# A change to a kernel

A Trainium2 kernel in raw Bass for eight cores. Each change is traced through the code before it is run; then its result is given, and at the end why.

## The inputs

From the reference program:

~~~python
kernel_name = 'mk_flamingo_gated_d1_seqx_r8_4e82dc'
~~~

The reference program's inputs, by name, type and shape, before any split over the cores:

~~~text
x: float32 [128, 64, 128]
ctx_1024: float32 [128, 64, 128]
mask_BxS2_bf1: bool [128, 64]
g_xattn: float32 [1]
g_ffn: float32 [1]
L0_xattn_gm: float32 [128]
L0_xattn_bm: float32 [128]
L0_xattn_gl: float32 [128]
L0_xattn_bl: float32 [128]
L0_xattn_Wq: float32 [128, 1024]
L0_xattn_Wk: float32 [128, 1024]
L0_xattn_Wv: float32 [128, 1024]
L0_xattn_Wo: float32 [1024, 128]
L0_ffn_U1: float32 [128, 32]
L0_ffn_V1: float32 [32, 512]
L0_ffn_b1: float32 [512]
L0_ffn_U2: float32 [512, 32]
L0_ffn_V2: float32 [32, 128]
L0_ffn_b2: float32 [128]
~~~

## The kernel

This version passes the check below. Parts that the changes do not touch are left out, as marked.

~~~python
from contextlib import ExitStack
import numpy as np
import concourse.bass as bass
from concourse import mybir
F32 = mybir.dt.float32
F32R = mybir.dt.float32r
BF16 = mybir.dt.bfloat16
U8 = mybir.dt.uint8
ALU = mybir.AluOpType
ACT = mybir.ActivationFunctionType
AX_X = mybir.AxisListType.X
NCORES = 8
P = 128
EPS = 1e-5
MASKED = 3.0e38
WARMING = 15
KEPT_WARM = 3
THIRDS = 3
FIRST = 1
GM, BM, GL, BL, G_XATTN, G_FFN, B1 = 0, 1, 2, 3, 4, 5, 6
GAMMA, BETA, B2 = 0, 1, 2
def flamingo_gated_block(
# ... lines 23 to 36 left out
):
    NG, _, GB, D = kv_in.shape
    NB = NG * GB
    F = mask.shape[0] // NB
    Q = P - F
    KV = F + Q
    NC = 2 * wqkT.shape[3]
    H = 2 * NC
    DH = P // 2
    R3, DFF = v1.shape
    FC, RANK = u2.shape[1:]
    GT = GB * Q
    TG = GT // P
    HB = NC // 2
    W2 = H * Q // 2
    SCALE = float(DH) ** -0.5
    N_COLS, N_ROWS = cols.shape[1], rows.shape[1]
    assert D == P and Q == DH and W2 == 512 and 2 * GT == 512 and FC == 4 and NG == 4 and TG == 2
    assert R3 == THIRDS * RANK and FC * RANK == P
    def wait(eng, sem, count):
        if count > 0:
            eng.wait_ge(sem, count)
    with ExitStack() as stack:
        def sb(name, shape, dt=F32):
            return stack.enter_context(nc.sbuf_tensor(name, shape, dt))
        def sem(name):
            return stack.enter_context(nc.semaphore(name))
# ... lines 64 to 82 left out
        u_lo = sb("u_lo", [P, 2, H, GB, Q], F32R)
        yT = sb("yT", [P, GT])
        v1_stack = sb("v1_stack", [R3, DFF], F32R)
        u1_sb = sb("u1_sb", [P, R3])
        u1_hi = sb("u1_hi", [P, R3], F32R)
        u1_lo = sb("u1_lo", [P, R3], F32R)
        u2_sb = sb("u2_sb", [P, FC, RANK])
        v2_sb = sb("v2_sb", [P, D])
        ident = sb("ident", [P, P])
# ... lines 92 to 111 left out
        rsum = sb("rsum", [P, 2, NC])
        v1_sb = w_qk[0:R3, 1, 0:FC, :].rearrange("p c d -> p (c d)")
        gelu = w_qk[:, :, :, :].rearrange("p a (c t) d -> p a c (t d)", c=FC)
        xhat = w_vo[:, 0, :, :]
        x1_b2 = w_vo[:, 1, :, :]
        pt_first = x1[:, :, :].rearrange("p t d -> p (t d)")
        fin = raw[:, 0:NB // 2, :]
        ones = tT[:, 1, 0, 0:4, :].rearrange("p h q -> p (h q)").bitcast(BF16)
        xT_hi = a_lo[:, 0:2 * TG, :].rearrange("p (e t) d -> p e (t d)", e=2)
        xT_lo = a_lo[:, 2 * TG:4 * TG, :].rearrange("p (e t) d -> p e (t d)", e=2)
        r_stack = a_lo[0:R3, 4 * TG:6 * TG, :].rearrange("p (e t) d -> p e (t d)", e=2)
        b_sum = (raw[:, NB // 2:NB // 2 + 4, :], raw[:, NB // 2 + 4:NB // 2 + 8, :], kv[:, 1, :, :], kvT[:, 0, :, :])
        u_last = tT[:, 0, :, :, :].rearrange("p b h q -> p (b h q)").rearrange("p (h b q) -> p h b q", h=H, b=GB)
        s_sb = kv[:, 0, :, :].rearrange("p (e t) d -> p e (t d)", e=2)
        r_mid, r_end = slice(RANK, 2 * RANK), slice(2 * RANK, R3)
        def of_unit(tile, n):
            return tile[:, 4 * n:4 * (n + 1), :]
        def tiles_of(i):
            first = TG * i if i < NG - 1 else TG * (NG - 1) + i - (NG - 1)
            return range(first, first + (TG if i < NG - 1 else 1))
        def in_pair(i):
            first = tiles_of(i)[0] % TG
            return min(i, NG - 1) % 2, slice(first, first + len(tiles_of(i)))
        def by_head(bank):
            return bank[:, :].rearrange("p (c d) -> p c d", d=D)
        bank = [stack.enter_context(nc.psum_tensor(f"bank{n}", [P, 512], F32)) for n in range(8)]
        sc_bank, tr_bank, u_bank, t_bank, y_bank = bank[0:2], bank[2:4], bank[4:6], bank[6], bank[7]
        FOLD_A = bank[0:4]
        T0_BANKS = [bank[n] for n in (4, 5, 6, 7)]
        T0_ON_ACT = (0, 2, 4, 5, 6)
        KVT_BANKS = [t_bank, tr_bank[0], y_bank, t_bank]
        FOLD_B = [bank[n] for n in (4, 5, 7, 5)]
        XT_BANKS = [t_bank, t_bank, t_bank, y_bank, y_bank]
        YN_BANKS = [t_bank, t_bank, y_bank]
        Y_LAST = bank[0:2]
        H_BANKS = [(bank[n], bank[n + 1]) for n in (2, 2, 2, 0)]
        s_bank = bank[4]
        O_BANKS = [bank[n] for n in (5, 5, 5, 5, 6)]
        raw_in = [sem(f"raw_in{n}") for n in range(3)]
        wqk_in = [sem(f"wqk_in{n}") for n in range(2)]
        wvo_in = sem("wvo_in")
        cols_in = sem("cols_in")
        rows_in = sem("rows_in")
        mask_in = sem("mask_in")
        ffn_w_in = sem("ffn_w_in")
        x_in_done = sem("x_in_done")
        ones_done = sem("ones_done")
        ident_zero = sem("ident_zero")
        ident_done = sem("ident_done")
        var_consts = sem("var_consts")
        gates_done = sem("gates_done")
# ... lines 163 to 204 left out
        y_last_done = sem("y_last_done")
        x1_done = sem("x1_done")
        x1_stats = sem("x1_stats")
        x1_mean_var = sem("x1_mean_var")
# ... lines 209 to 214 left out
        xT_hi_done = sem("xT_hi_done")
        xT_lo_done = sem("xT_lo_done")
        ffn_hi_done = sem("ffn_hi_done")
        ffn_lo_done = sem("ffn_lo_done")
        r_done = sem("r_done")
        r_hi_done = sem("r_hi_done")
        r_lo_done = sem("r_lo_done")
        h_done = sem("h_done")
        s_done = sem("s_done")
        s_out = sem("s_out")
        gelu_done = sem("gelu_done")
# ... lines 226 to 228 left out
        RAW_OF = (0, 1, 2, 2)
        block = stack.enter_context(nc.Block())
        @block.sync
        def _(sp):
            sp.dma_start(raw[:, 0:GB, :], kv_in[0]).then_inc(raw_in[0], 16)
            sp.dma_start(col[:, :], cols).then_inc(cols_in, 16)
            sp.dma_start(w_qk[:, :, NC // 2:NC, :], wqkT[1]).then_inc(wqk_in[1], 16)
            sp.dma_start(raw[:, GB:2 * GB, :], kv_in[1]).then_inc(raw_in[1], 16)
            for i, w in enumerate((wvT, wo)):
                sp.dma_start(w_vo[:, i, :, :], w).then_inc(wvo_in, 16)
            sp.dma_start(raw[:, 2 * GB:NB, :].rearrange("p (g b) d -> p g b d", b=GB),
                         kv_in[2:NG].rearrange("g p b d -> p g b d")).then_inc(raw_in[2], 16)
            sp.wait_ge(fold_a, 4)
            for dst, src in ((u1_sb[:, :], u1), (v1_sb, v1), (u2_sb[:, :, :], u2), (v2_sb[:, :], v2)):
                sp.dma_start(dst, src).then_inc(ffn_w_in, 16)
            sp.wait_ge(u_done, 2 * FIRST)
            sp.dma_start(x1[:, :, :], x_in).then_inc(x_in_done, 16)
            for i in range(NG + 1):
                tiles = slice(tiles_of(i)[0], tiles_of(i)[-1] + 1)
                sp.wait_ge(fin_done, i + 1)
                sp.dma_start(out[:, tiles, :], fin[:, tiles, :]).then_inc(stored, 16)
            sp.wait_ge(stored, 16 * (NG + 1))
        @block.tensor
        def _(pe):
            def split3(dst, w_hi, w_lo, m_hi, m_lo, first=True, last=True):
                pe.matmul(dst, w_hi, m_hi, start=first, stop=False)
                pe.matmul(dst, w_hi, m_lo, start=False, stop=False)
                return pe.matmul(dst, w_lo, m_hi, start=False, stop=last)
            def fold(dst, n, j, left, right):
                c, rows_of = 4 * (n // 2) + j, slice(DH * (n % 2), DH * (n % 2 + 1))
                return pe.matmul(dst[:, j * P:(j + 1) * P], left[rows_of, c, :], right[rows_of, c, :],
                                 start=True, stop=True)
# ... lines 261 to 273 left out
            def t_pair(dst, g, p):
                for n in range(2):
                    h = 2 * p + n
                    mm = split3(dst[:, n * GT:(n + 1) * GT], a_hi[:, h, :], a_lo[:, h, :],
                                latT_hi[:, g % 2, :, :].rearrange("p b q -> p (b q)"),
                                latT_lo[:, g % 2, :, :].rearrange("p b q -> p (b q)"))
                return mm
            def t_first(p):
                if p == 0:
                    pe.wait_ge(latT_lo_done, 1)
                if p % 2 == 0:
                    pe.wait_ge(a_lo_done, p // 2 + 1)
                if p == 2:
                    pe.wait_ge(kvT_out, 2)
                elif p >= 4:
                    pe.wait_ge(t0_out_act if p % 2 == 0 else t0_out_dve, (p - 4) // 2 + 1)
                t_pair(T0_BANKS[p % 4], 0, p).then_inc(t0_done, 1)
            def scores(s, h):
                g, k = s // GB, s % GB
                if g == 0:
                    if k == 0:
                        pe.wait_ge(t0_out_act, 2 if h == 0 else len(T0_ON_ACT))
                        pe.wait_ge(t0_out_dve, 2 if h == 0 else NC - len(T0_ON_ACT))
                elif k == 0 and h == 0:
                    pe.wait_ge(t_out, NC * g)
                wait(pe, exp_done, 2 * (s - 1) + h + 1)
                for n in range(HB):
                    c = HB * h + n
# ... lines 302 to 305 left out
            def t_beside(g, p):
                if p == 0:
                    pe.wait_ge(latT_lo_done, g + 1)
                    if g == 1:
                        pe.wait_ge(t0_out_act, len(T0_ON_ACT))
                    elif g == 2:
                        pe.wait_ge(t_out, NC)
                    else:
                        pe.wait_ge(kvT_out, 2 * g + 2)
                else:
                    pe.wait_ge(t_out, NC * (g - 1) + p)
                    if p == NC - 2:
                        wait(pe, x1_done, g - 2)
                t_pair(t_bank, g, p).then_inc(t_done, 1)
            def u_half(s, h):
                e, b = s // GB % 2, s % GB
                if s == 0 and h == 0:
                    pe.wait_ge(kv_done, 1)
                elif h == 0 and (s == FIRST or b == 0):
                    pe.wait_ge(kv_lo_done, s // GB + 1)
                pe.wait_ge(pT_lo_done, 2 * s + h + 1)
                if s == 0:
                    pe.wait_ge(b_lo_done, 4 if h else 1)
                wait(pe, u_lo_done if s <= NB - GB else u_hi_done, 2 * (s - 1) + h + 1)
                half = slice(h * W2, (h + 1) * W2)
                if s < FIRST:
                    mm = pe.matmul(u_bank[h][:, :], kv[:, 0, b, :], pt_first[:, half], start=True, stop=True)
                else:
                    mm = split3(u_bank[h][:, :], kv_hi[:, e, b, :], kv_lo[:, e, b, :], pt_hi[:, half], pt_lo[:, half])
                mm.then_inc(u_done, 1)
            def p_transposes(s, h):
                if s == 0 and h == 0:
                    pe.wait_ge(kvT_out, 4)
                wait(pe, pT_lo_done, 2 * (s - 1) + h + 1)
                pe.wait_ge(probs_done, 2 * s + h + 1)
                for n in range(HB):
                    mm = pe.transpose(tr_bank[h][:, n * P:(n + 1) * P], probs[:, s % 2, HB * h + n, :], ident[:, :])
                mm.then_inc(pT_done, 1)
            def y_quarter(g, c):
                if c == 0:
                    wait(pe, yT_out, g)
                    if g == 0:
                        pe.wait_ge(b_lo_done, 4)
                        pe.wait_ge(kvT_out, 6)
                pe.wait_ge(u_lo_done, 2 * GB * (g + 1) - (1 if c < 2 else 0))
                for h in range(H // 4 * c, H // 4 * (c + 1)):
                    mm = split3(y_bank[:, 0:GT], b_hi[:, h, :], b_lo[:, h, :],
                                u_hi[:, g % 2, h, :, :].rearrange("p b q -> p (b q)"),
                                u_lo[:, g % 2, h, :, :].rearrange("p b q -> p (b q)"),
# ... lines 355 to 357 left out
            def y_transposes(g):
                pe.wait_ge(yT_out, g + 1)
                if g == 0:
                    pe.wait_ge(t_out, NC * (g + 2) + 6)
                elif g == 1:
                    pe.wait_ge(xT_lo_done, 1)
                for t in range(TG):
                    mm = pe.transpose(YN_BANKS[g][:, t * P:(t + 1) * P], yT[:, t * P:(t + 1) * P], ident[:, :])
                mm.then_inc(y_nat, 1)
            def y_last(t, n):
                pe.wait_ge(u_hi_done, 2 * (NB - GB + 2 * (t + 1)) - 1 + n)
                if n == 0:
                    pe.wait_ge(exp_done, 2 * NB - 1 + t)
                    pe.wait_ge(b_sum_done, 4)
                for h in range(H // 2 * n, H // 2 * (n + 1)):
                    mm = pe.matmul(Y_LAST[t][:, 0:D],
                                   u_last[:, h, 2 * t:2 * t + 2, :].rearrange("p b q -> p (b q)"), b_sum[h // 4][:, h % 4, :],
                                   start=(h == 0), stop=(h == H - 1))
                if n == 1:
                    mm.then_inc(y_last_done, 1)
            def x_transposes(i):
                pe.wait_ge(xhat_done, i + 1)
                if i == 0:
                    pe.wait_ge(t_out, NC * (NG - 1))
                elif i < NG - 1:
                    pe.wait_ge(r_lo_done, i)
                elif i == NG:
                    pe.wait_ge(xT_lo_done, NG)
                for tile in tiles_of(i):
                    t = tile % TG
                    mm = pe.transpose(XT_BANKS[i][:, t * P:(t + 1) * P], xhat[:, tile, :], ident[:, :])
                mm.then_inc(xT_done, 1)
            def r_product(g):
                if g == 0:
                    pe.wait_ge(ffn_lo_done, 2)
                    pe.wait_ge(x1_done, 2)
                pe.wait_ge(xT_lo_done, g + 1 if g < NG - 1 else NG + 1)
                split3(XT_BANKS[g][0:R3, GT:2 * GT], u1_hi[:, :], u1_lo[:, :], xT_hi[:, g % 2, :],
                       xT_lo[:, g % 2, :]).then_inc(r_done, 1)
            def h_half(g, n):
                if n == 0:
                    pe.wait_ge(r_lo_done, g + 1)
                if g == 0:
                    pe.wait_ge(pT_lo_done, 2 * NB - 1 + n)
                elif g == 3:
                    pe.wait_ge(x1_done, NG + n)
                else:
                    pe.wait_ge(gelu_done, FC * (g - 1) + 2 * (n + 1))
                for i in range(2):
                    c = slice((2 * n + i) * P, (2 * n + i + 1) * P)
                    mm = pe.matmul(H_BANKS[g][n][:, i * GT:(i + 1) * GT], v1_stack[:, c], r_stack[:, g % 2, :],
                                   start=True, stop=True)
                mm.then_inc(h_done, 1)
            def s_product(g):
                pe.wait_ge(gelu_done, FC * (g + 1))
                if g == 0:
                    pe.wait_ge(u_hi_done, 2 * NB - 1)
                else:
                    pe.wait_ge(s_out, g)
                for c in range(FC):
                    mm = pe.matmul(s_bank[c * RANK:(c + 1) * RANK, 0:GT], u2_sb[:, c, :], gelu[:, g % 2, c, :],
                                   start=True, stop=True)
                mm.then_inc(s_done, 1)
            def ffn_out(i):
                pe.wait_ge(s_out, i + 1)
                if i == 0:
                    pe.wait_ge(u_hi_done, 2 * NB)
                elif i < NG:
                    pe.wait_ge(fin_done, i)
                for tile in tiles_of(i):
                    t = tile % TG
                    mm = pe.matmul(O_BANKS[i][:, t * P:(t + 1) * P], s_sb[:, in_pair(i)[0], t * P:(t + 1) * P],
                                   v2_sb[:, :], start=True, stop=True)
                mm.then_inc(o_done, 1)
            def b_fold(m):
                if m == 0:
                    pe.wait_ge(wvo_in, 32)
                    pe.wait_ge(t0_out_act, 4)
                else:
                    pe.wait_ge(b_lo_done, 2)
                    pe.wait_ge(t0_out_dve, NC - len(T0_ON_ACT))
                for j in range(4):
                    for n in (2 * m, 2 * m + 1):
                        mm = fold(FOLD_B[n], n, j, w_vo[:, 0, :, :], w_vo[:, 1, :, :])
                        if j == 3:
                            mm.then_inc(fold_b, 1)
            def a_fold(m):
                pe.wait_ge(wqk_in[m], 16)
                for j in range(4):
                    for n in (2 * m, 2 * m + 1):
                        mm = fold(FOLD_A[n], n, j, w_qk[:, 0, :, :], w_qk[:, 1, :, :])
                        if j == 3:
                            mm.then_inc(fold_a, 1)
            def keep_warm(n):
                for _ in range(n):
                    pe.matmul(y_bank[:, :], ones[:, 0:P], ones[:, :], start=True, stop=True)
            pe.wait_ge(ones_done, 1)
            keep_warm(18)
# ... lines 456 to 589 left out
            y_quarter(2, 1)
            r_product(0)
            u_half(12, 0)
            u_half(12, 1)
# ... lines 594 to 608 left out
            y_last(0, 1)
            r_product(1)
            y_transposes(2)
            u_half(15, 0)
            u_half(15, 1)
            h_half(0, 0)
            y_last(1, 0)
            h_half(0, 1)
            y_last(1, 1)
            h_half(1, 0)
            x_transposes(2)
            x_transposes(3)
            s_product(0)
            h_half(1, 1)
            r_product(2)
            x_transposes(4)
            ffn_out(0)
            r_product(3)
            h_half(2, 0)
            h_half(2, 1)
            s_product(1)
            h_half(3, 0)
            h_half(3, 1)
            ffn_out(1)
            s_product(2)
            s_product(3)
            ffn_out(2)
            ffn_out(3)
            ffn_out(4)
        @block.scalar
        def _(act):
            def kvT_rows(g):
                return KVT_BANKS[g][:, :].rearrange("p (b f) -> p b f", b=GB)
            def latents(g):
                e = g % 2
                wait(act, scores_done, 2 * GB * (g - 1))
                if g == 0:
                    act.wait_ge(cols_in, 16)
                act.wait_ge(kvT_done, g + 1)
                act.activation(latT_hi[:, e, :, :], kvT_rows(g)[:, :, F:KV], ACT.Identity, scale=col[:, GL:GL + 1],
                               bias=col[:, BL:BL + 1]).then_inc(latT_hi_done, 1)
                act.activation(kvT[:, e, :, F:KV], kvT_rows(g)[:, :, F:KV], ACT.Identity, scale=col[:, GL:GL + 1],
                               bias=col[:, BL:BL + 1]).then_inc(kvT_out, 1)
            def context(g):
                act.activation(kvT[:, g % 2, :, 0:F], kvT_rows(g)[:, :, 0:F], ACT.Identity, scale=col[:, GM:GM + 1],
                               bias=col[:, BM:BM + 1]).then_inc(kvT_out, 1)
            def a_hi_part(n):
                act.wait_ge(fold_a, n + 1)
                act.activation(of_unit(a_hi, n), by_head(FOLD_A[n]), ACT.Copy, scale=SCALE).then_inc(a_hi_done, 1)
            def t_to_sbuf(src, e, p):
                return act.activation(tT[:, e, :, 2 * p:2 * p + 2, :].rearrange("p b h q -> p h b q"),
                                      src[:, :].rearrange("p (h b q) -> p h b q", h=2, b=GB), ACT.Copy)
            def t_first(p):
                act.wait_ge(t0_done, p + 1)
                t_to_sbuf(T0_BANKS[p % 4], 0, p).then_inc(t0_out_act, 1)
            def t_beside(g, p):
                if p == 0:
                    wait(act, scores_done, 2 * GB * (g - 1))
                act.wait_ge(t_done, NC * (g - 1) + p + 1)
                t_to_sbuf(t_bank, g % 2, p).then_inc(t_out, 1)
            def exp_half(s, h):
                e = s % 2
                act.wait_ge(max_done, 2 * s + h + 1)
                wait(act, pT_done, 2 * (s - 2) + h + 1)
                for n in range(HB):
                    c = HB * h + n
                    mm = act.activation(probs[:, e, c, :], sc_bank[h][:, n * P:(n + 1) * P], ACT.Exp,
                                        bias=neg_max[:, e, c:c + 1], accum_out=sums[:, e, c:c + 1])
                mm.then_inc(exp_done, 1)
            def pt_hi_half(s, h):
                wait(act, u_done, 2 * (s - 1) + h + 1)
                act.wait_ge(pT_done, 2 * s + h + 1)
                act.activation(pt_hi[:, h * W2:(h + 1) * W2], tr_bank[h][:, :], ACT.Copy).then_inc(pT_hi_done, 1)
            def u_hi_half(s, h):
                if s == 2 * GB and h == 0:
                    act.wait_ge(y_done, 1)
                if s == NB - GB and h == 0:
                    act.wait_ge(scores_done, 2 * (NB - GB))
                act.wait_ge(u_done, 2 * s + h + 1)
                heads = slice(H // 2 * h, H // 2 * (h + 1))
                dst = u_hi[:, s // GB % 2, heads, s % GB, :] if s < NB - GB else u_last[:, heads, s % GB, :]
                act.activation(dst, u_bank[h][:, :].rearrange("p (h q) -> p h q", q=Q), ACT.Copy).then_inc(u_hi_done, 1)
            def y_to_sbuf(g):
                act.wait_ge(y_done, g + 1)
                wait(act, y_nat, g)
                act.activation(yT[:, :], y_bank[:, 0:GT], ACT.Copy).then_inc(yT_out, 1)
            def b_hi_part(n):
                act.wait_ge(fold_b, n + 1)
                act.activation(of_unit(b_hi, n), by_head(FOLD_B[n]), ACT.Copy).then_inc(b_hi_done, 1)
            def xT_hi_part(i):
                e, t = in_pair(i)
                cols_of = slice(t.start * P, t.stop * P)
                act.wait_ge(xT_done, i + 1)
                act.activation(xT_hi[:, e, cols_of], XT_BANKS[i][:, cols_of], ACT.Copy).then_inc(xT_hi_done, 1)
            def r_hi_part(g):
                act.wait_ge(r_done, g + 1)
                act.activation(r_stack[:, g % 2, :], XT_BANKS[g][0:R3, GT:2 * GT], ACT.Copy).then_inc(r_hi_done, 1)
            def load_exp_table():
                act.wait_ge(half_done, 1)
                act.activation(gelu_table[:, :], minus_half[:, 0:1], ACT.Tanh)
            def gates():
                act.wait_ge(cols_in, 16)
                act.activation(tanh_g[:, :], col[:, G_XATTN:G_FFN + 1], ACT.Tanh).then_inc(gates_done, 1)
            def load_gelu_table():
                act.activation(gelu_table[:, :], tanh_g[:, 0:1], ACT.Gelu_apprx_tanh)
            def gelu_chunk(g, c):
                if c % 2 == 0:
                    act.wait_ge(h_done, 2 * g + c // 2 + 1)
                if c == 0:
                    wait(act, s_done, g - 1)
                act.activation(gelu[:, g % 2, c, :], H_BANKS[g][c // 2][:, (c % 2) * GT:(c % 2 + 1) * GT],
                               ACT.Gelu_apprx_tanh, bias=col[:, B1 + c:B1 + c + 1]).then_inc(gelu_done, 1)
            act.dma_start(w_qk[:, :, 0:NC // 2, :], wqkT[0]).then_inc(wqk_in[0], 16)
            act.dma_start(mask_u8[:, :, :].rearrange("p b f -> p (b f)"),
                          mask.partition_broadcast(P)).then_inc(mask_in, 16)
            act.dma_start(row[:, :, :], rows).then_inc(rows_in, 16)
            load_exp_table()
            a_hi_part(0)
            latents(0)
            a_hi_part(1)
            a_hi_part(2)
            gates()
            a_hi_part(3)
            context(0)
            t_first(0)
            t_first(2)
# ... lines 735 to 853 left out
            pt_hi_half(13, 1)
            r_hi_part(0)
            u_hi_half(12, 0)
            u_hi_half(12, 1)
# ... lines 858 to 869 left out
            u_hi_half(15, 0)
            r_hi_part(1)
            u_hi_half(15, 1)
            load_gelu_table()
            gelu_chunk(0, 0)
            gelu_chunk(0, 1)
            gelu_chunk(0, 2)
            gelu_chunk(0, 3)
            gelu_chunk(1, 0)
            xT_hi_part(2)
            xT_hi_part(3)
            gelu_chunk(1, 1)
            gelu_chunk(1, 2)
            r_hi_part(2)
            xT_hi_part(4)
            gelu_chunk(1, 3)
            r_hi_part(3)
            gelu_chunk(2, 0)
            gelu_chunk(2, 1)
            gelu_chunk(2, 2)
            gelu_chunk(2, 3)
            gelu_chunk(3, 0)
            gelu_chunk(3, 1)
            gelu_chunk(3, 2)
            gelu_chunk(3, 3)
        @block.vector
        def _(dve):
            def statistics(g):
                dve.wait_ge(raw_in[RAW_OF[g]], 16)
                for b in range(GB):
                    mm = dve.bn_stats(kv_st[:, g % 2, b, :], raw[:, GB * g + b, :])
                mm.then_inc(ln_stats, 1)
            def mean_var(g):
                dve.wait_ge(ln_stats, g + 1)
                for b in range(GB):
                    mm = dve.bn_aggr(kv_mv[:, g % 2, b, :], kv_st[:, g % 2, b, :])
                mm.then_inc(ln_mean_var, 1)
            def variance(g):
                dve.wait_ge(ln_mean_var, g + 1)
                dve.tensor_scalar(kv_w[:, g % 2, :], kv_mv[:, g % 2, :, 1], var_mul[:, 0:1], var_add[:, 0:1],
                                  ALU.mult, ALU.add).then_inc(ln_var, 1)
            def standardise(g):
                e = g % 2
                dve.wait_ge(ln_rstd, g + 1)
                for b in range(GB):
                    mm = dve.tensor_scalar(raw[:, GB * g + b, :], raw[:, GB * g + b, :], kv_mv[:, e, b, 0:1],
                                           kv_r[:, e, b:b + 1], ALU.subtract, ALU.mult)
                mm.then_inc(z_done, 1)
            def lat_lo(g):
                dve.wait_ge(kvT_out, 2 * g + 1)
                dve.tensor_tensor(latT_lo[:, g % 2, :, :], kvT[:, g % 2, :, F:KV], latT_hi[:, g % 2, :, :].bitcast(F32),
                                  ALU.subtract).then_inc(latT_lo_done, 1)
            def a_lo_part(n):
                dve.wait_ge(a_hi_done, n + 1)
                dve.scalar_tensor_tensor(of_unit(a_lo, n), by_head(FOLD_A[n]), SCALE, of_unit(a_hi, n).bitcast(F32),
                                         ALU.mult, ALU.subtract).then_inc(a_lo_done, 1)
            def b_lo_part(n):
                dve.wait_ge(b_hi_done, n + 1)
                dve.tensor_tensor(of_unit(b_lo, n), by_head(FOLD_B[n]), of_unit(b_hi, n).bitcast(F32),
                                  ALU.subtract).then_inc(b_lo_done, 1)
            def t_first(p):
                dve.wait_ge(t0_done, p + 1)
                dve.tensor_copy(tT[:, 0, :, 2 * p:2 * p + 2, :].rearrange("p b h q -> p h b q"),
                                T0_BANKS[p % 4][:, :].rearrange("p (h b q) -> p h b q", h=2, b=GB)
                                ).then_inc(t0_out_dve, 1)
            def mask_half(s, h):
                if s == 0:
                    dve.wait_ge(mask_done, 1)
                dve.wait_ge(scores_done, 2 * s + h + 1)
                v = sc_bank[h][:, :].rearrange("p (n f) -> p n f", n=HB)[:, :, 0:F]
                dve.tensor_tensor(v, v, mask_add[:, s, :].unsqueeze(1).to_broadcast([P, HB, F]),
                                  ALU.add).then_inc(masked, 1)
            def max_half(s, h):
                dve.wait_ge(masked, 2 * s + h + 1)
                dve.tensor_reduce(neg_max[:, s % 2, HB * h:HB * (h + 1)],
                                  sc_bank[h][:, :].rearrange("p (n f) -> p n f", n=HB), AX_X, ALU.max,
                                  negate=True).then_inc(max_done, 1)
            def rsum_half(s, h):
                dve.wait_ge(exp_done, 2 * s + h + 1)
                half = slice(HB * h, HB * (h + 1))
                dve.reciprocal(rsum[:, s % 2, half], sums[:, s % 2, half]).then_inc(rsum_done, 1)
            def pt_half(s, h):
                wait(dve, u_done, 2 * (s - 1) + h + 1)
                dve.wait_ge(pT_done, 2 * s + h + 1)
                dve.tensor_copy(pt_first[:, h * W2:(h + 1) * W2], tr_bank[h][:, :]).then_inc(pT_lo_done, 1)
            def pt_lo_half(s, h):
                half = slice(h * W2, (h + 1) * W2)
                dve.wait_ge(pT_hi_done, 2 * (s - FIRST) + h + 1)
                dve.tensor_tensor(pt_lo[:, half], tr_bank[h][:, :], pt_hi[:, half].bitcast(F32),
                                  ALU.subtract).then_inc(pT_lo_done, 1)
            def u_lo_half(s, h):
                e, b, heads = s // GB % 2, s % GB, slice(H // 2 * h, H // 2 * (h + 1))
                dve.wait_ge(u_hi_done, 2 * s + h + 1)
                dve.tensor_tensor(u_lo[:, e, heads, b, :], u_bank[h][:, :].rearrange("p (h q) -> p h q", q=Q),
                                  u_hi[:, e, heads, b, :].bitcast(F32), ALU.subtract).then_inc(u_lo_done, 1)
            def add_attention(i):
                tiles = slice(tiles_of(i)[0], tiles_of(i)[-1] + 1)
                if i < NG - 1:
                    dve.wait_ge(y_nat, i + 1)
                    y = YN_BANKS[i][:, 0:GT]
                else:
                    dve.wait_ge(y_last_done, i - (NG - 1) + 1)
                    y = Y_LAST[i - (NG - 1)][:, 0:D]
                if i == 0:
                    dve.wait_ge(x_in_done, 16)
                    dve.wait_ge(gates_done, 1)
                dve.scalar_tensor_tensor(x1[:, tiles, :], y.rearrange("p (t d) -> p t d", d=D), tanh_g[:, 0:1],
                                         x1[:, tiles, :], ALU.mult, ALU.add).then_inc(x1_done, 1)
            def x1_statistics(i):
                dve.wait_ge(x1_done, i + 1)
                for tile in tiles_of(i):
                    mm = dve.bn_stats(x1_st[:, in_pair(i)[0], tile % TG, :], x1[:, tile, :])
                mm.then_inc(x1_stats, 1)
            def x1_mean(i):
                dve.wait_ge(x1_stats, i + 1)
                for tile in tiles_of(i):
                    e = in_pair(i)[0]
                    mm = dve.bn_aggr(x1_mv[:, e, tile % TG, :], x1_st[:, e, tile % TG, :])
                mm.then_inc(x1_mean_var, 1)
            def x1_variance(i):
                e, t = in_pair(i)
                dve.wait_ge(x1_mean_var, i + 1)
                dve.tensor_scalar(x1_w[:, e, t], x1_mv[:, e, t, 1], EPS, None, ALU.add).then_inc(x1_var, 1)
            def x1_normalised(i):
                dve.wait_ge(x1_rstd, i + 1)
                for tile in tiles_of(i):
                    e, t = in_pair(i)[0], tile % TG
                    mm = dve.tensor_scalar(xhat[:, tile, :], x1[:, tile, :], x1_mv[:, e, t, 0:1],
                                           x1_r[:, e, t:t + 1], ALU.subtract, ALU.mult)
                mm.then_inc(xhat_done, 1)
            def xT_lo_part(i):
                e, t = in_pair(i)
                cols_of = slice(t.start * P, t.stop * P)
                dve.wait_ge(xT_hi_done, i + 1)
                dve.tensor_tensor(xT_lo[:, e, cols_of], XT_BANKS[i][:, cols_of], xT_hi[:, e, cols_of].bitcast(F32),
                                  ALU.subtract).then_inc(xT_lo_done, 1)
            def ffn_lo():
                dve.wait_ge(ffn_hi_done, 1)
                dve.tensor_tensor(u1_lo[:, :], u1_sb[:, :], u1_hi[:, :].bitcast(F32),
                                   ALU.subtract).then_inc(ffn_lo_done, 1)
                dve.tensor_tensor(v1_stack[r_end, :], v1_sb[r_end, :], v1_stack[r_end, :].bitcast(F32),
                                   ALU.subtract).then_inc(ffn_lo_done, 1)
            def r_lo_part(g):
                dve.wait_ge(r_hi_done, g + 1)
                dve.tensor_tensor(r_stack[r_mid, g % 2, :], XT_BANKS[g][r_mid, GT:2 * GT],
                                  r_stack[r_mid, g % 2, :].bitcast(F32), ALU.subtract).then_inc(r_lo_done, 1)
            def s_to_sbuf(i):
                e, t = in_pair(i)
                cols_of = slice(t.start * P, t.stop * P)
                dve.wait_ge(s_done, min(i, NG - 1) + 1)
                wait(dve, o_done, min(i, NG - 1) - 1)
                dve.tensor_copy(s_sb[:, e, cols_of], s_bank[:, cols_of]).then_inc(s_out, 1)
            def finish(i):
                t = in_pair(i)[1]
                tiles = slice(tiles_of(i)[0], tiles_of(i)[-1] + 1)
                dve.wait_ge(o_done, i + 1)
                dve.wait_ge(x1_b2_done, min(i, NG - 1) + 1)
                o = O_BANKS[i][:, t.start * P:t.stop * P]
                dve.scalar_tensor_tensor(fin[:, tiles, :], o.rearrange("p (t d) -> p t d", d=D), tanh_g[:, 1:2],
                                         x1_b2[:, tiles, :], ALU.mult, ALU.add).then_inc(fin_done, 1)
            dve.memset(ones[:, :], 1.0).then_inc(ones_done, 1)
            dve.memset(var_mul[0:F, :], 1.0)
            dve.memset(var_mul[F:P, :], 1.0 + EPS)
            dve.memset(var_add[0:F, :], EPS)
            dve.memset(var_add[F:P, :], EPS * EPS).then_inc(var_consts, 1)
            dve.wait_ge(var_consts, 1)
            statistics(0)
# ... lines 1037 to 1222 left out
            pt_lo_half(13, 1)
            r_lo_part(0)
            rsum_half(15, 0)
            x1_normalised(1)
# ... lines 1227 to 1237 left out
            x1_mean(3)
            r_lo_part(1)
            x1_variance(2)
            x1_variance(3)
            x1_normalised(2)
            x1_normalised(3)
            add_attention(4)
            x1_statistics(4)
            x1_mean(4)
            x1_variance(4)
            xT_lo_part(2)
            xT_lo_part(3)
            x1_normalised(4)
            s_to_sbuf(0)
            xT_lo_part(4)
            r_lo_part(2)
            finish(0)
            r_lo_part(3)
            s_to_sbuf(1)
            finish(1)
            s_to_sbuf(2)
            s_to_sbuf(3)
            s_to_sbuf(4)
            finish(2)
            finish(3)
            finish(4)
        @block.gpsimd
        def _(pool):
            def norm_half(s, h):
                pool.wait_ge(rsum_done, 2 * s + h + 1)
                v = probs[:, s % 2, HB * h:HB * (h + 1), :]
                pool.tensor_tensor(v, v, rsum[:, s % 2, HB * h:HB * (h + 1)].unsqueeze(2).to_broadcast([P, HB, KV]),
                                   ALU.mult).then_inc(probs_done, 1)
            def scale_rows(g):
                if g == 0:
                    pool.wait_ge(rows_in, 16)
                pool.wait_ge(z_done, g + 1)
                if g == 2:
                    pool.wait_ge(u_done, 2 * FIRST)
                if g >= 2:
                    pool.wait_ge(kv_lo_done, g - 1)
                pool.tensor_tensor(kv[:, g % 2, :, :], raw[:, GB * g:GB * (g + 1), :],
                                   row[:, GAMMA:GAMMA + 1, :].to_broadcast([P, GB, D]), ALU.mult).then_inc(kv_scaled, 1)
            def shift_rows(g):
                pool.wait_ge(kv_scaled, g + 1)
                pool.tensor_tensor(kv[:, g % 2, :, :], kv[:, g % 2, :, :],
                                   row[:, BETA:BETA + 1, :].to_broadcast([P, GB, D]), ALU.add).then_inc(kv_done, 1)
            def rows_hi(g):
                pool.wait_ge(kv_done, g + 1)
                wait(pool, u_done, 2 * GB * (g - 1))
                pool.tensor_copy(kv_hi[:, g % 2, :, :], kv[:, g % 2, :, :]).then_inc(kv_hi_done, 1)
            def rows_lo(g):
                pool.wait_ge(kv_hi_done, g + 1)
                pool.tensor_tensor(kv_lo[:, g % 2, :, :], kv[:, g % 2, :, :], kv_hi[:, g % 2, :, :].bitcast(F32),
                                   ALU.subtract).then_inc(kv_lo_done, 1)
            def x1_with_b2(g):
                tiles = slice(TG * g, TG * (g + 1))
                if g == 0:
                    pool.wait_ge(b2_done, 1)
                pool.wait_ge(x1_done, g + 1 if g < NG - 1 else NG + 1)
                pool.tensor_tensor(x1_b2[:, tiles, :], x1[:, tiles, :],
                                   b2_gated[:, :].unsqueeze(1).to_broadcast([P, TG, D]), ALU.add).then_inc(x1_b2_done, 1)
            def rstd(g):
                if g == 0:
                    pool.wait_ge(half_done, 1)
                pool.wait_ge(ln_var, g + 1)
                pool.tensor_tensor(kv_r[:, g % 2, :], kv_w[:, g % 2, :], minus_half[:, :], ALU.pow).then_inc(ln_rstd, 1)
            def mask_rows():
                pool.wait_ge(mask_in, 16)
                pool.tensor_scalar(mask_add[:, :, :].rearrange("p b f -> p (b f)"),
                                   mask_u8[:, :, :].rearrange("p b f -> p (b f)"), -1.0, MASKED, ALU.add,
                                   ALU.mult).then_inc(mask_done, 1)
            def b2_gate():
                pool.wait_ge(gates_done, 1)
                pool.wait_ge(rows_in, 16)
                pool.tensor_scalar(b2_gated[:, :], row[:, B2, :], tanh_g[:, 1:2], None, ALU.mult).then_inc(b2_done, 1)
            def ffn_hi():
                pool.wait_ge(ffn_w_in, 64)
                pool.tensor_copy(u1_hi[:, :], u1_sb[:, :])
                pool.tensor_copy(v1_stack[:, :], v1_sb).then_inc(ffn_hi_done, 1)
            def x1_scale(i):
                e, t = in_pair(i)
                pool.wait_ge(x1_var, i + 1)
                pool.tensor_tensor(x1_r[:, e, t], x1_w[:, e, t], minus_half[:, t], ALU.pow).then_inc(x1_rstd, 1)
            def b_sum_part(n):
                heads = slice(4 * n, 4 * (n + 1))
                if n == 0:
                    pool.wait_ge(kvT_done, NG)
                    pool.wait_ge(kv_scaled, NG)
                    pool.wait_ge(b_lo_done, 4)
                elif n == 2:
                    pool.wait_ge(kv_lo_done, NG)
                elif n == 3:
                    pool.wait_ge(scores_done, 2 * (NB - GB))
                pool.tensor_tensor(b_sum[n], b_hi[:, heads, :].bitcast(F32), b_lo[:, heads, :].bitcast(F32),
                                   ALU.add).then_inc(b_sum_done, 1)
# ... lines 1334 to 1406 left out
def kernel(x, ctx_1024, mask_BxS2_bf1, g_xattn, g_ffn, L0_xattn_gm, L0_xattn_bm, L0_xattn_gl, L0_xattn_bl,
# ... lines 1408 to 1412 left out
    B, Q, D = x.shape
    F = ctx.shape[1]
    NB = B // NCORES
    def by_pair_of_heads(w):
        return np.ascontiguousarray(np.asarray(w).reshape(-1, 2, 4, P // 2, D).transpose(1, 3, 0, 2, 4).reshape(P, -1, D))
    def in_halves(*ws):
        return np.ascontiguousarray(np.stack([by_pair_of_heads(w).reshape(P, 2, -1, D) for w in ws]).transpose(2, 1, 0, 3, 4))
    def down(v, n=P):
        return np.broadcast_to(np.asarray(v).reshape(1, -1), (n, np.asarray(v).size))
# ... lines 1422 to 1426 left out
    shared = {
# ... lines 1428 to 1430 left out
        "u1": np.tile(u1, (1, THIRDS)), "v1": np.tile(np.asarray(L0_ffn_V1), (THIRDS, 1)),
        "u2": np.ascontiguousarray(u2.reshape(-1, P, u2.shape[1]).transpose(1, 0, 2)),
        "v2": np.tile(np.asarray(L0_ffn_V2), (u2.shape[0] // P, 1)),
# ... lines 1434 to 1445 left out
    args = [nc.dram_tensor(n, maps[0][n].shape, mybir.dt.from_np(maps[0][n].dtype), kind="ExternalInput").ap()
            for n in names]
    out = nc.dram_tensor("out", maps[0]["x_in"].shape, F32, kind="ExternalOutput").ap()
# ... lines 1449 to 1452 left out
~~~

## The check

Each version is built for the chip and then run in the instruction-level simulator with its race detector on. The run must end, and the outputs must be finite and agree with the reference within bounds. A version can fail by a data race, a semaphore race, a deadlock, NaN or inf, wrong values, a read of memory that it has not written, or a refusal by the build. The simulator fills memory that was never written with NaN and refuses most reads of bytes that still belong to an earlier tile. The race detector takes semaphore waits and drains, with what follows from them, as order. Queue order serves between TensorE's matmuls and transposes, except in the row-tile case below; on another engine it does not order a compute instruction's write after an earlier compute instruction's read, whatever the distance. It also counts as data races, when nothing orders them, two engines on one PSUM bank and 32-partition quadrant, reads included; two matmuls from different row tiles of one tiling mode into one bank and quadrant; and two Pool instructions in which different Q7 cores both read or both write the same 16 partitions, the cores being counted from each operand's start partition. A wait on an engine's compute instruction covers its earlier compute instructions. Most reads of SBUF or PSUM bytes last written under another tensor's name are refused, padding included.

## Change 1, to the kernel above

~~~diff
--- before.py
+++ after.py
@@ -132,6 +132,15 @@
         def in_pair(i):
             first = tiles_of(i)[0] % TG
             return min(i, NG - 1) % 2, slice(first, first + len(tiles_of(i)))
+        def cols_of(i):
+            t = in_pair(i)[1]
+            return slice(t.start * P, t.stop * P)
+        def r_cols(i):
+            return slice(GT + cols_of(i).start, GT + cols_of(i).stop)
+        def h_cols(i, c):
+            n = c % 2 if i < NG - 1 else c
+            width = len(tiles_of(i)) * P
+            return slice(n * width, (n + 1) * width)
         def by_head(bank):
             return bank[:, :].rearrange("p (c d) -> p c d", d=D)
         bank = [stack.enter_context(nc.psum_tensor(f"bank{n}", [P, 512], F32)) for n in range(8)]
@@ -141,10 +150,10 @@
         T0_ON_ACT = (0, 2, 4, 5, 6)
         KVT_BANKS = [t_bank, tr_bank[0], y_bank, t_bank]
         FOLD_B = [bank[n] for n in (4, 5, 7, 5)]
-        XT_BANKS = [t_bank, t_bank, t_bank, y_bank, y_bank]
+        XT_BANKS = [t_bank, t_bank, t_bank, y_bank, bank[1]]
         YN_BANKS = [t_bank, t_bank, y_bank]
         Y_LAST = bank[0:2]
-        H_BANKS = [(bank[n], bank[n + 1]) for n in (2, 2, 2, 0)]
+        H_BANKS = [(bank[2], bank[3])] * 3 + [(bank[0],) * 2, (y_bank,) * 2]
         s_bank = bank[4]
         O_BANKS = [bank[n] for n in (5, 5, 5, 5, 6)]
         raw_in = [sem(f"raw_in{n}") for n in range(3)]
@@ -381,42 +390,40 @@
                     pe.wait_ge(t_out, NC * (NG - 1))
                 elif i < NG - 1:
                     pe.wait_ge(r_lo_done, i)
-                elif i == NG:
-                    pe.wait_ge(xT_lo_done, NG)
                 for tile in tiles_of(i):
                     t = tile % TG
                     mm = pe.transpose(XT_BANKS[i][:, t * P:(t + 1) * P], xhat[:, tile, :], ident[:, :])
                 mm.then_inc(xT_done, 1)
-            def r_product(g):
-                if g == 0:
+            def r_product(i):
+                if i == 0:
                     pe.wait_ge(ffn_lo_done, 2)
                     pe.wait_ge(x1_done, 2)
-                pe.wait_ge(xT_lo_done, g + 1 if g < NG - 1 else NG + 1)
-                split3(XT_BANKS[g][0:R3, GT:2 * GT], u1_hi[:, :], u1_lo[:, :], xT_hi[:, g % 2, :],
-                       xT_lo[:, g % 2, :]).then_inc(r_done, 1)
-            def h_half(g, n):
+                e, part = in_pair(i)[0], cols_of(i)
+                pe.wait_ge(xT_lo_done, i + 1)
+                split3(XT_BANKS[i][0:R3, r_cols(i)], u1_hi[:, :], u1_lo[:, :], xT_hi[:, e, part],
+                       xT_lo[:, e, part]).then_inc(r_done, 1)
+            def h_half(i, n):
                 if n == 0:
-                    pe.wait_ge(r_lo_done, g + 1)
-                if g == 0:
+                    pe.wait_ge(r_lo_done, i + 1)
+                if i == 0:
                     pe.wait_ge(pT_lo_done, 2 * NB - 1 + n)
-                elif g == 3:
-                    pe.wait_ge(x1_done, NG + n)
+                elif i < NG - 1:
+                    pe.wait_ge(gelu_done, FC * (i - 1) + 2 * (n + 1))
                 else:
-                    pe.wait_ge(gelu_done, FC * (g - 1) + 2 * (n + 1))
-                for i in range(2):
-                    c = slice((2 * n + i) * P, (2 * n + i + 1) * P)
-                    mm = pe.matmul(H_BANKS[g][n][:, i * GT:(i + 1) * GT], v1_stack[:, c], r_stack[:, g % 2, :],
-                                   start=True, stop=True)
+                    pe.wait_ge(x1_done, i + 1)
+                for c in (2 * n, 2 * n + 1):
+                    mm = pe.matmul(H_BANKS[i][n][:, h_cols(i, c)], v1_stack[:, c * P:(c + 1) * P],
+                                   r_stack[:, in_pair(i)[0], cols_of(i)], start=True, stop=True)
                 mm.then_inc(h_done, 1)
-            def s_product(g):
-                pe.wait_ge(gelu_done, FC * (g + 1))
-                if g == 0:
+            def s_product(i):
+                pe.wait_ge(gelu_done, FC * (i + 1))
+                if i == 0:
                     pe.wait_ge(u_hi_done, 2 * NB - 1)
                 else:
-                    pe.wait_ge(s_out, g)
+                    pe.wait_ge(s_out, i)
                 for c in range(FC):
-                    mm = pe.matmul(s_bank[c * RANK:(c + 1) * RANK, 0:GT], u2_sb[:, c, :], gelu[:, g % 2, c, :],
-                                   start=True, stop=True)
+                    mm = pe.matmul(s_bank[c * RANK:(c + 1) * RANK, cols_of(i)], u2_sb[:, c, :],
+                                   gelu[:, in_pair(i)[0], c, cols_of(i)], start=True, stop=True)
                 mm.then_inc(s_done, 1)
             def ffn_out(i):
                 pe.wait_ge(s_out, i + 1)
@@ -625,15 +632,19 @@
             ffn_out(0)
             r_product(3)
             h_half(2, 0)
+            r_product(4)
             h_half(2, 1)
             s_product(1)
             h_half(3, 0)
             h_half(3, 1)
             ffn_out(1)
             s_product(2)
+            h_half(4, 0)
+            h_half(4, 1)
             s_product(3)
             ffn_out(2)
             ffn_out(3)
+            s_product(4)
             ffn_out(4)
         @block.scalar
         def _(act):
@@ -696,13 +707,13 @@
                 act.wait_ge(fold_b, n + 1)
                 act.activation(of_unit(b_hi, n), by_head(FOLD_B[n]), ACT.Copy).then_inc(b_hi_done, 1)
             def xT_hi_part(i):
-                e, t = in_pair(i)
-                cols_of = slice(t.start * P, t.stop * P)
+                e = in_pair(i)[0]
                 act.wait_ge(xT_done, i + 1)
-                act.activation(xT_hi[:, e, cols_of], XT_BANKS[i][:, cols_of], ACT.Copy).then_inc(xT_hi_done, 1)
-            def r_hi_part(g):
-                act.wait_ge(r_done, g + 1)
-                act.activation(r_stack[:, g % 2, :], XT_BANKS[g][0:R3, GT:2 * GT], ACT.Copy).then_inc(r_hi_done, 1)
+                act.activation(xT_hi[:, e, cols_of(i)], XT_BANKS[i][:, cols_of(i)], ACT.Copy).then_inc(xT_hi_done, 1)
+            def r_hi_part(i):
+                act.wait_ge(r_done, i + 1)
+                act.activation(r_stack[:, in_pair(i)[0], cols_of(i)], XT_BANKS[i][0:R3, r_cols(i)],
+                               ACT.Copy).then_inc(r_hi_done, 1)
             def load_exp_table():
                 act.wait_ge(half_done, 1)
                 act.activation(gelu_table[:, :], minus_half[:, 0:1], ACT.Tanh)
@@ -711,12 +722,14 @@
                 act.activation(tanh_g[:, :], col[:, G_XATTN:G_FFN + 1], ACT.Tanh).then_inc(gates_done, 1)
             def load_gelu_table():
                 act.activation(gelu_table[:, :], tanh_g[:, 0:1], ACT.Gelu_apprx_tanh)
-            def gelu_chunk(g, c):
-                if c % 2 == 0:
-                    act.wait_ge(h_done, 2 * g + c // 2 + 1)
+            def gelu_chunk(i, c):
+                if i < NG - 1 and c % 2 == 0:
+                    act.wait_ge(h_done, 2 * i + c // 2 + 1)
+                elif c == 0:
+                    act.wait_ge(h_done, 2 * i + 2)
                 if c == 0:
-                    wait(act, s_done, g - 1)
-                act.activation(gelu[:, g % 2, c, :], H_BANKS[g][c // 2][:, (c % 2) * GT:(c % 2 + 1) * GT],
+                    wait(act, s_done, min(i, NG - 1) - 1)
+                act.activation(gelu[:, in_pair(i)[0], c, cols_of(i)], H_BANKS[i][c // 2][:, h_cols(i, c)],
                                ACT.Gelu_apprx_tanh, bias=col[:, B1 + c:B1 + c + 1]).then_inc(gelu_done, 1)
             act.dma_start(w_qk[:, :, 0:NC // 2, :], wqkT[0]).then_inc(wqk_in[0], 16)
             act.dma_start(mask_u8[:, :, :].rearrange("p b f -> p (b f)"),
@@ -886,12 +899,17 @@
             r_hi_part(3)
             gelu_chunk(2, 0)
             gelu_chunk(2, 1)
+            r_hi_part(4)
             gelu_chunk(2, 2)
             gelu_chunk(2, 3)
             gelu_chunk(3, 0)
             gelu_chunk(3, 1)
             gelu_chunk(3, 2)
             gelu_chunk(3, 3)
+            gelu_chunk(4, 0)
+            gelu_chunk(4, 1)
+            gelu_chunk(4, 2)
+            gelu_chunk(4, 3)
         @block.vector
         def _(dve):
             def statistics(g):
@@ -998,10 +1016,9 @@
                                            x1_r[:, e, t:t + 1], ALU.subtract, ALU.mult)
                 mm.then_inc(xhat_done, 1)
             def xT_lo_part(i):
-                e, t = in_pair(i)
-                cols_of = slice(t.start * P, t.stop * P)
+                e, part = in_pair(i)[0], cols_of(i)
                 dve.wait_ge(xT_hi_done, i + 1)
-                dve.tensor_tensor(xT_lo[:, e, cols_of], XT_BANKS[i][:, cols_of], xT_hi[:, e, cols_of].bitcast(F32),
+                dve.tensor_tensor(xT_lo[:, e, part], XT_BANKS[i][:, part], xT_hi[:, e, part].bitcast(F32),
                                   ALU.subtract).then_inc(xT_lo_done, 1)
             def ffn_lo():
                 dve.wait_ge(ffn_hi_done, 1)
@@ -1009,16 +1026,15 @@
                                    ALU.subtract).then_inc(ffn_lo_done, 1)
                 dve.tensor_tensor(v1_stack[r_end, :], v1_sb[r_end, :], v1_stack[r_end, :].bitcast(F32),
                                    ALU.subtract).then_inc(ffn_lo_done, 1)
-            def r_lo_part(g):
-                dve.wait_ge(r_hi_done, g + 1)
-                dve.tensor_tensor(r_stack[r_mid, g % 2, :], XT_BANKS[g][r_mid, GT:2 * GT],
-                                  r_stack[r_mid, g % 2, :].bitcast(F32), ALU.subtract).then_inc(r_lo_done, 1)
+            def r_lo_part(i):
+                e, part = in_pair(i)[0], cols_of(i)
+                dve.wait_ge(r_hi_done, i + 1)
+                dve.tensor_tensor(r_stack[r_mid, e, part], XT_BANKS[i][r_mid, r_cols(i)],
+                                  r_stack[r_mid, e, part].bitcast(F32), ALU.subtract).then_inc(r_lo_done, 1)
             def s_to_sbuf(i):
-                e, t = in_pair(i)
-                cols_of = slice(t.start * P, t.stop * P)
-                dve.wait_ge(s_done, min(i, NG - 1) + 1)
+                dve.wait_ge(s_done, i + 1)
                 wait(dve, o_done, min(i, NG - 1) - 1)
-                dve.tensor_copy(s_sb[:, e, cols_of], s_bank[:, cols_of]).then_inc(s_out, 1)
+                dve.tensor_copy(s_sb[:, in_pair(i)[0], cols_of(i)], s_bank[:, cols_of(i)]).then_inc(s_out, 1)
             def finish(i):
                 t = in_pair(i)[1]
                 tiles = slice(tiles_of(i)[0], tiles_of(i)[-1] + 1)
@@ -1254,12 +1270,13 @@
             finish(0)
             r_lo_part(3)
             s_to_sbuf(1)
+            r_lo_part(4)
             finish(1)
             s_to_sbuf(2)
             s_to_sbuf(3)
-            s_to_sbuf(4)
             finish(2)
             finish(3)
+            s_to_sbuf(4)
             finish(4)
         @block.gpsimd
         def _(pool):
~~~

### Trace

1. The hunks in order.
- Helpers: `cols_of(i)`, `r_cols(i)` and `h_cols(i, c)` are new. `XT_BANKS[4]` moves from `y_bank` (bank 7) to bank 1. `H_BANKS` grows to five entries, (2,3) three times, then (0,0) and (7,7).
- PE functions: `x_transposes(4)` loses its wait on `xT_lo_done`. `r_product`, `h_half` and `s_product` now run per i in 0..4 on `cols_of(i)`, with changed waits.
- PE order: `r_product(4)`, `h_half(4, 0..1)` and `s_product(4)` are added.
- ACT: `xT_hi_part`, `r_hi_part` and `gelu_chunk` go per i. `r_hi_part(4)` and `gelu_chunk(4, 0..3)` are added.
- DVE: `xT_lo_part`, `r_lo_part` and `s_to_sbuf` go per i. `r_lo_part(4)` is added and `s_to_sbuf(4)` moves after `finish(3)`.

2. Indices. P=128, GT=256, NG=4, TG=2. `tiles_of` gives 0-1, 2-3, 4-5, 6 and 7. `in_pair` gives (0, 0:2), (1, 0:2), (0, 0:2), (1, 0:1) and (1, 1:2). So `cols_of` is 0:256 for i<3, 0:128 for i=3 and 128:256 for i=4. `r_cols` is 256:512, then 256:384, then 384:512. `h_cols` for i<3 is (c%2)·256 with width 256, as before. For i≥3 it is c·128 with width 128, so four chunks fill the 512 columns of one bank exactly. RANK=32 and R3=96; NC=8, so `gelu` is [P, 2, 4, 256] and its slices fit.

3. Names. The local variables called `cols_of` are gone from the three functions that now call the helper, so no local shadows it there. `H_BANKS` and `XT_BANKS` both have five entries for i=4.

4. Does bank 1 get overwritten under a reader at `x_transposes(4)`? Its last contents are `Y_LAST[1]`, read by `add_attention(4)`. The transposes wait for `xhat_done` 5, which comes from `x1_normalised(4)`, later than `add_attention(4)` on the chain x1_done, x1_stats, x1_mean_var, x1_var, x1_rstd. Softmax readers of bank 1 are behind `exp_done, 2 * NB - 1 + t` = 32 in `y_last(1, 0)`. `H_BANKS[3]` no longer names bank 1. Nothing left in bank 1 is read late.

5. Within bank 1: transpose to columns 128:256, `xT_hi_part(4)` after xT_done 5, `xT_lo_part(4)` after xT_hi_done 5, `r_product(4)` after `xT_lo_done, i + 1` = 5, `r_hi_part(4)` after r_done 5, `r_lo_part(4)` after r_hi_done 5. Each engine follows a semaphore. The removed wait `xT_lo_done, NG` protected bank 7 only, which `x_transposes(4)` no longer touches.

6. Bank 7. `r_product(3)` now waits xT_lo_done 4 rather than 5. The only transposed readers there are `xT_hi_part(3)` and `xT_lo_part(3)`; 4 covers both. `h_half(4, 0)` then overwrites all 512 columns. Could `r_lo_part(3)` still be reading? `r_lo_done, i + 1` = 5 comes from `r_lo_part(4)`, later than `r_lo_part(3)` on DVE, and that covers `r_hi_part(3)` through r_hi_done 4.

7. Bank 0 for i=3. `h_half(3, n)` waits `x1_done` 4, the increment of `add_attention(3)`, which read `Y_LAST[0]`. `h_half(3,1)` once needed 5 because it wrote bank 1; both halves now write bank 0. Both halves share one bank, so ACT reading while PE writes would be a collision. `gelu_chunk(3, 0)` waits `h_done, 2 * i + 2` = 8 and `gelu_chunk(4, 0)` waits 10, so PE has finished each bank before the first read.

8. Has_written bits. The second to fourth h matmuls clear bits in the shared bank, but each is start and stop alone. By the Trainium skill's PSUM page `first_mm` clears bits, not data, so the earlier chunks remain. `split3` in `r_product(4)` runs three consecutive matmuls, with nothing else in bank 1 between them.

9. SBUF reuse of xT_hi and xT_lo, e=1. The old reader is `r_product(1)`, ahead of `x_transposes(3)` and `(4)` on PE; ACT waits their xT_done, and DVE follows ACT. `r_product(3)` reads 0:128 while part 4 writes 128:256, which is disjoint.

10. r_stack, e=1. The old readers are `h_half(1, 0..1)`. `r_product(3)` and `(4)` follow them on PE, so r_done 4 and 5 cover them. `h_half(3)` reads 0:128, written by r_hi/r_lo part 3; `r_hi_part(4)` writes 128:256. All 96 rows are written by ACT before `r_mid` is replaced by DVE.

11. gelu, e=1. `wait(act, s_done, min(i, NG - 1) - 1)` is 2 for i=3 and i=4, covering `s_product(1)`. The e=0 slot for i=2 needs s_done 1. `s_product(3)` waits gelu_done 16 and `s_product(4)` 20; the ACT order of chunks yields those counts exactly. Columns read equal columns written.

12. Bank 4 and s_sb. `s_product(3)` waits s_out 3; `s_product(4)` waits s_out 4, so `s_to_sbuf(3)` has finished reading the bank. `s_to_sbuf(4)` waits s_done 5. It writes s_sb[1, 128:256], whose old reader `ffn_out(1)` is covered by o_done 2. `ffn_out(4)` writes bank 6 after s_out 5; bank 6's last readers were ordered by r_lo_done 3 at `h_half(2, 0)`.

13. Deadlock, first stretch. PE reaches `r_product(3)` (xT_lo 4), `h_half(2,0)` (r_lo 3, gelu 6) and `r_product(4)` (xT_lo 5). DVE before `xT_lo_part(4)` needs s_done 1, from `s_product(0)`, already earlier on PE. ACT's `xT_hi_part(4)` follows `r_hi_part(2)`, fed by `r_product(2)`. `gelu_chunk(1,3)` gives gelu 8 without waiting on `r_product(4)`.

14. Deadlock, middle. ACT `r_hi_part(3)`, chunks (2,0) and (2,1) (h_done 5, s_done 1), then `r_hi_part(4)` (r_done 5) all have producers already past. DVE `s_to_sbuf(1)` needs s_done 2; PE gives it after `h_half(2,1)`, which needs gelu 8 only. `h_half(3)` needs r_lo 4, ahead of `s_to_sbuf(1)`. `ffn_out(1)` needs s_out 2 and fin_done 1. Then `s_product(2)` needs gelu 12, and `h_half(4)` needs r_lo 5, which sits before `finish(1)` on DVE.

15. Deadlock, end. `s_product(3)` needs gelu 16 and s_out 3; `s_to_sbuf(3)` then gives s_out 4. `ffn_out(2)` needs fin_done 2 and gives o_done 3; `finish(2)` gives fin_done 3; `ffn_out(3)` runs; `s_product(4)` gives s_done 5 after gelu 20. On DVE, `finish(3)` takes o_done 4, then `s_to_sbuf(4)`, PE `ffn_out(4)`, `finish(4)`. No cycle. Had `s_to_sbuf(4)` stayed before `finish(2)`, `ffn_out(3)` would have blocked it; the move matches the PE order.

16. Legality. Float32r moving slices of 128 columns are even and contiguous. Start partitions are 0, 32, 64 and 96 as before. DVE's `r_lo_part` takes one PSUM input and one SBUF input on `r_mid`. Each changed semaphore is incremented by one engine in order, so no wait can be met by two candidates.

17. Left-out lines set earlier bank use, but the new accesses are guarded by late printed waits. The riskiest access is `h_half(4, 0)` over bank 7, closed by `pe.wait_ge(r_lo_done, i + 1)` with i=4; next is `x_transposes(4)` into bank 1, closed by xhat_done 5. Nothing stays open, so a pass is expected.

Verdict before the run: it passes the check (chance of passing: 94 in 100).

### Result

The version passed the check.

## Why change 1 passed

A near version deadlocked:

~~~text
DeadlockException: Deadlock detected!
simulate(): machine quiescent with 12 timeline(s) still parked — deadlock:
  Core 0: ACT waits for PE, PE waits for DVE, DVE waits for ACT.
  Core 0: ACT is stuck at I-1725 (Activation, kernel.py:714): xT_done (Sem167) is 4 and must be >= 5. PE I-1171 (Matmult, kernel.py:397) would add 1, but PE is stuck at it.
  Core 0: PE is stuck at I-1171 (Matmult, kernel.py:397): r_lo_done (Sem174) is 2 and must be >= 3. DVE I-2243 (TensorTensor, kernel.py:1034) would add 1, but comes 1 instruction after I-2241, where DVE is stuck; 2 more instructions would add to it.
[cut]
~~~

From that version to this one:

~~~diff
--- before.py
+++ after.py
@@ -151,8 +151,8 @@
         KVT_BANKS = [t_bank, tr_bank[0], y_bank, t_bank]
         FOLD_B = [bank[n] for n in (4, 5, 7, 5)]
-        XT_BANKS = [t_bank, t_bank, t_bank, y_bank, t_bank]
+        XT_BANKS = [t_bank, t_bank, t_bank, y_bank, bank[1]]
         YN_BANKS = [t_bank, t_bank, y_bank]
         Y_LAST = bank[0:2]
-        H_BANKS = [(bank[2], bank[3])] * 3 + [(bank[0],) * 2, (bank[1],) * 2]
+        H_BANKS = [(bank[2], bank[3])] * 3 + [(bank[0],) * 2, (y_bank,) * 2]
         s_bank = bank[4]
         O_BANKS = [bank[n] for n in (5, 5, 5, 5, 6)]
@@ -391,6 +391,4 @@
                 elif i < NG - 1:
                     pe.wait_ge(r_lo_done, i)
-                elif i == NG:
-                    pe.wait_ge(r_lo_done, NG - 1)
                 for tile in tiles_of(i):
                     t = tile % TG
@@ -1272,6 +1270,6 @@
             finish(0)
             r_lo_part(3)
+            s_to_sbuf(1)
             r_lo_part(4)
-            s_to_sbuf(1)
             finish(1)
             s_to_sbuf(2)
~~~

Unit 4 transposes early: PE issues `x_transposes(4)` after `r_product(2)`, while DVE issues `xT_lo_part(4)` before `r_lo_part(2)`. Its bank must therefore be free without waiting for `r_lo_part(2)`.

`XT_BANKS = [t_bank, t_bank, t_bank, y_bank, bank[1]]` provides that. The last reader of bank 1 before it, `add_attention(4)`, lies behind `pe.wait_ge(xhat_done, i + 1)` = 5 through the x1 chain, so no further wait is needed.

The near version put unit 4 in `t_bank`. Bank 6 still held unit 2's r columns, so it needed `pe.wait_ge(r_lo_done, NG - 1)` = 3. Its message shows PE at I-1171 with r_lo_done 2, ACT at I-1725 wanting xT_done 5, and DVE at I-2241, before I-2243 that would give the third count. I-2241 is likely `xT_lo_part(4)`, as "DVE waits for ACT". The cycle comes from code and message: in-order queues and a wait whose producer sits behind its own dependent.

The second reuse is bank 7: `h_half(4, 0)` and then `h_half(4, 1)` overwrite unit 3's columns only after `r_lo_done, i + 1` = 5, which covers `r_lo_part(3)` and, through r_hi_done 4, `r_hi_part(3)`. The swap of `s_to_sbuf(1)` and `r_lo_part(4)` does not bear on the printed cycle.

On a chip. No chip run of this version is shown, and a pass in the simulator leaves that open.

The trace in hindsight. The forecast was right. Steps 4 and 5 decide it: bank 1 is free at xhat_done 5, and the removed wait guarded only bank 7. Step 13 walks the stretch where the near version stopped and finds every producer ahead. One detail of step 6 is false: `h_half(4, 0)` writes chunks 0 and 1, columns 0:256, and not all 512; `h_half(4, 1)` writes 256:512, where unit 3's r columns lie. Both follow the wait on r_lo_done 5, so the ordering argument stands. The pass settles in the simulator the queue orders of steps 13 to 15 and the bank reuse of steps 4, 6, 7 and 12. Step 15's remark about `s_to_sbuf(4)` placed before `finish(2)` follows from the code but was not run. Step 17 concedes that earlier bank use lies partly in left-out lines; it rests on the late printed waits instead.

To carry over. When a product is split into smaller units that reuse a PSUM bank, check that the wait protecting the bank's old reader is not met only by an instruction queued behind one that needs the new write.
